# A change to a kernel

A Trainium2 kernel in raw Bass. Each change is traced through the code before it is run; then its result is given, and at the end why.

## The inputs

The reference program's inputs, by name, type and shape:

~~~text
x: float32 [8, 256, 512]
ctx_2048: float32 [8, 256, 512]
mask_BxSx4224_bf0: bool [8, 256, 1056]
mask_1xSxS2_ff0: float32 [1, 256, 256]
L0_xattn_wq: float32 [512, 512]
L0_xattn_wk: float32 [512, 512]
L0_xattn_wv: float32 [512, 512]
L0_xattn_wo: float32 [512, 512]
L0_ffn_gate_w: float32 [2048, 512]
L0_ffn_gate_b: float32 [2048]
L0_ffn_val_w: float32 [2048, 512]
L0_ffn_val_b: float32 [2048]
L0_ffn_out_w: float32 [512, 2048]
L0_ffn_out_b: float32 [512]
L1_xattn_Wq: float32 [512, 2048]
L1_xattn_bq: float32 [2048]
L1_xattn_Wk: float32 [512, 512]
L1_xattn_bk: float32 [512]
L1_xattn_Wv: float32 [512, 512]
L1_xattn_bv: float32 [512]
L1_xattn_Wo: float32 [2048, 512]
L1_xattn_qn_w: float32 [128]
L1_xattn_kn_w: float32 [128]
L1_ffn_router_w: float32 [8, 512]
L1_ffn_gate_w: float32 [8, 512, 352]
L1_ffn_up_w: float32 [8, 512, 352]
L1_ffn_down_w: float32 [8, 352, 512]
L1_ffn_s_gate_w: float32 [512, 704]
L1_ffn_s_gate_b: float32 [704]
L1_ffn_s_up_w: float32 [512, 704]
L1_ffn_s_up_b: float32 [704]
L1_ffn_s_down_w: float32 [704, 512]
L1_ffn_s_down_b: float32 [512]
~~~

## The kernel

This version passes the check below. Parts that the changes do not touch are left out, as marked.

~~~python
from contextlib import ExitStack
import concourse.bass as bass
from concourse import mybir
ALU = mybir.AluOpType
ACT = mybir.ActivationFunctionType
AX = mybir.AxisListType
F32 = mybir.dt.float32
F32R = mybir.dt.float32r
BF16 = mybir.dt.bfloat16
U32 = mybir.dt.uint32
P = 128
D = 512
KD = D // P
ROUND = 12582912.0
LN_EPS = 1e-5
def at(count):
    return count + 1
# ... lines 18 to 36 left out
        self.hi = ctx.enter_context(nc.sbuf_tensor(name + "_hi", shape, F32R))
        self.lo = ctx.enter_context(nc.sbuf_tensor(name + "_lo", shape, F32R))
# ... lines 39 to 49 left out
        self.hi = ctx.semaphore(name + "_hi_written")
        self.lo = ctx.semaphore(name + "_lo_written")
def layernorm_stats(dve, ctx_sems, X, stats, mv, tiles):
    s_stats, s_mv = ctx_sems
# ... lines 54 to 59 left out
    T = B * S // P
# ... lines 61 to 64 left out
        def sb(name, shape, dt=F32):
            return ctx.enter_context(nc.sbuf_tensor("a0_" + name, shape, dt))
        def sem(name):
            return ctx.semaphore("a0_" + name)
# ... lines 69 to 73 left out
        wq, wk, wv, wo = W
        wraw = [sb(f"wraw{j}", [P, KD, D]) for j in range(2)]
        stats = sb("stats", [P, T, 6])
        mv = sb("mv", [P, T, 2])
        std = sb("std", [P, T])
        rstd = sb("rstd", [P, T])
        xn = sb("xn", [P, QT, D])
        xT = pair("xT", [P, KD, S])
# ... lines 82 to 97 left out
        s_stats, s_mv, s_std, s_rstd = sem("stats"), sem("mean_var"), sem("std"), sem("rstd")
# ... lines 99 to 101 left out
        s_xn = sem("xn")
        tr, q, k, v, o, pt = (flow(n) for n in ("xT", "q", "k", "v", "o", "pT"))
        s_scores, s_nmax, s_exp, s_rden = sem("scores"), sem("nmax"), sem("exp"), sem("rden")
        s_proj, s_added = sem("projected"), sem("added")
# ... lines 106 to 222 left out
            def norm(i):
                for t in range(QT):
                    dve.tensor_scalar(xn[:, t:t + 1, :], X[:, bass.ds(i * QT + t, 1), :], mv[:, bass.ds(i * QT + t, 1), 0],
                                      rstd[:, bass.ds(i * QT + t, 1)], ALU.subtract, ALU.mult).then_inc(s_xn, 1)
# ... lines 227 to 381 left out
def bitlinear_weights(nc, banks, eps, ones, w_dram, wq, gamma):
# ... lines 383 to 385 left out
    C = FR // CH
    with Phase(nc) as ctx:
        def sb(name, shape, dt=F32):
            return ctx.enter_context(nc.sbuf_tensor("bw_" + name, shape, dt))
        def sem(name):
            return ctx.semaphore("bw_" + name)
        raw = [sb(f"raw{j}", [P, FR]) for j in range(N)]
        junk = sb("junk", [P, FR], BF16)
        magic = sb("magic", [P, 1])
# ... lines 395 to 398 left out
        s_magic, s_asum, s_tot, s_g, s_rg = (sem(n) for n in ("magic", "abs_sum", "total", "gamma", "rgamma"))
        s_sc, s_min, s_done = sem("scaled"), sem("min"), sem("ternary")
# ... lines 401 to 424 left out
        def _(dve):
            n = 0
            for j in range(N):
# ... lines 428 to 434 left out
                dve.tensor_scalar(raw[j][:], raw[j][:], rgamma[:, j:j + 1], ROUND, ALU.mult, ALU.add).then_inc(s_sc, 1)
                dve.wait_ge(s_sc, at(j + 1))
                dve.tensor_scalar(w, raw[j][:], ROUND, 1.0, ALU.subtract, ALU.min).then_inc(s_min, 1)
                dve.wait_ge(s_min, at(j + 1))
                dve.tensor_scalar(w, w, -1.0, None, ALU.max).then_inc(s_done, 1)
def ffn0(nc, banks, X, eps, ident, ones, w_dram, b_dram, T):
# ... lines 441 to 446 stand in the diff
        def sem(name):
            return ctx.semaphore("f0_" + name)
        wg, wv = (sb(n, [P, KD, H], BF16) for n in ("wg", "wv"))
# ... lines 450 to 498 stand in the diff
        def _(pool):
# ... lines 500 to 659 stand in the diff
                    last.then_inc(s_hT, 1)
            def down(t):
# ... lines 662 to 682 stand in the diff
    QT = S // P
    HD = P
    RMS_EPS = 1e-6
    with Phase(nc) as ctx:
        def sb(name, shape, dt=F32):
            return ctx.enter_context(nc.sbuf_tensor("kv_" + name, shape, dt))
        def sem(name):
            return ctx.semaphore("kv_" + name)
        wk, wv = (Pair(ctx, nc, "kv_" + n, [P, KD, D]) for n in ("wk", "wv"))
# ... lines 692 to 694 left out
        bv = sb("bv", [P, D])
        stats = sb("stats", [P, T, 6])
        mv = sb("mv", [P, T, 2])
        std, rstd = sb("std", [P, T]), sb("rstd", [P, T])
        xn = sb("xn", [P, QT, D])
# ... lines 700 to 708 left out
        tb, kb, ktb, vb = banks[0:2], banks[2:4], banks[4:6], banks[6:8]
        s_const = sem("constants")
        s_small, s_w, s_whi, s_wlo, s_wn = (sem(n) for n in ("small_loaded", "w_loaded", "w_hi", "w_lo", "norm_weight"))
        s_stats, s_mv, s_std, s_rstd = sem("stats"), sem("mean_var"), sem("std"), sem("rstd")
        s_c, s_chi, s_clo = [sem(f"ctxT{j}_loaded") for j in range(2)], sem("ctxT_hi"), sem("ctxT_lo")
        s_xn = sem("xn")
        tr = Flow(ctx, nc, "kv_xT")
        s_k, s_kf, s_ksq, s_krms, s_rk, s_kn, s_kt = (sem(n) for n in (
            "k_product", "k_biased", "k_squares_summed", "k_rms", "k_rrms", "k_normed", "k_transposed"))
        s_khi, s_klo, s_v, s_vf, s_vhi, s_vlo = (sem(n) for n in ("k_hi", "k_lo", "v_product", "v_biased", "v_hi", "v_lo"))
# ... lines 719 to 894 left out
    C = NB * S
    NC = B // NB
    HG = 4
    CT = C // P
# ... lines 899 to 902 left out
        def sb(name, shape, dt=F32):
            return ctx.enter_context(nc.sbuf_tensor("a1_" + name, shape, dt))
        def sem(name):
            return ctx.semaphore("a1_" + name)
        def pair(name, shape):
            return Pair(ctx, nc, "a1_" + name, shape)
        wq, wo = pair("wq", [P, KD, HG * HD]), pair("wo", [P, HG, D])
# ... lines 910 to 924 left out
        qb, scb, ptb, ob, ssb = banks[0:2], banks[2:4], banks[4:6], banks[6], banks[7]
# ... lines 926 to 928 left out
        s_k, s_v = ([sem(f"{n}{j}_loaded") for j in range(2)] for n in "KV")
# ... lines 930 to 933 left out
        s_out, s_added = sem("out"), sem("added")
# ... lines 935 to 1020 left out
            def transposed(u):
                for b in range(NB):
                    act.wait_ge(ft.mm, at(u * NB + b + 1))
                    act.activation(pT[b].hi[:], ptb[b][:].rearrange("p (k s) -> p k s", k=QT), ACT.Copy).then_inc(ft.hi, 1)
# ... lines 1025 to 1081 left out
            def transposed(u):
                for b in range(NB):
                    dve.wait_ge(ft.hi, at(u * NB + b + 1))
                    dve.tensor_tensor(pT[b].lo[:], ptb[b][:].rearrange("p (k s) -> p k s", k=QT), f32(pT[b].hi[:]),
                                      ALU.subtract).then_inc(ft.lo, 1)
# ... lines 1087 to 1089 left out
            def add(n, c):
                for t in range(CT):
                    dve.wait_ge(s_out, at(n * CT + t + 1))
                    row = X[:, c * CT + t, :]
                    dve.tensor_tensor(row, row, ptb[t % 2][:], ALU.add).then_inc(s_added, 1)
# ... lines 1095 to 1217 left out
def router_shared(nc, banks, X, eps, ident, ones, weight, slot, tile_expert, token, rw_dram, sdb_dram, gw_dram, uw_dram,
                  dw_dram, gb_dram, ub_dram, xn_dram, table_dram, E0, T, E, I, NT, TT):
    TOP = 2
    C = 512
    NC = T * P // C
    CT = C // P
    MT = [(m, min(P, I - m)) for m in range(0, I, P)]
    M = len(MT)
    full, tail = I // P, MT[-1][1]
    with Phase(nc) as ctx:
        def sb(name, shape, dt=F32):
            return ctx.enter_context(nc.sbuf_tensor("r_" + name, shape, dt))
        def sem(name):
            return ctx.semaphore("r_" + name)
        wg, wu = (Pair(ctx, nc, f"r_{n}", [P, KD, I]) for n in ("wg", "wu"))
        wd = Pair(ctx, nc, "r_wd", [P, M, D])
        graw, uraw, draw = sb("graw", [P, KD, I]), sb("uraw", [P, KD, I]), sb("draw", [P, M, D])
        gbias, ubias = sb("gbias", [P, 1, M]), sb("ubias", [P, 1, M])
        sg = [sb(f"sg{j}", [P, C]) for j in range(2)]
        hf = [sb(f"hf{j}", [P, C]) for j in range(2)]
        h = Pair(ctx, nc, "r_h", [P, M, C])
# ... lines 1239 to 1244 stand in the diff
        std, rstd = sb("std", [P, T]), sb("rstd", [P, T])
        xn = [sb(f"xn{j}", [P, D]) for j in range(CT)]
# ... lines 1247 to 1250 left out
        before = sb("before", [P, P])
# ... lines 1252 to 1258 left out
        logits = sb("logits", [P, T, E])
# ... lines 1260 to 1267 left out
        gb, ub, yb, tb = banks[0:2], banks[2:4], banks[4:6], banks[6:8]
        s_ld, s_w, s_const = sem("loaded"), sem("w_loaded"), sem("constants")
        s_whi, s_wlo, s_rw = sem("w_hi"), sem("w_lo"), sem("router_weight_lo")
        s_stats, s_mv, s_std, s_rstd = sem("stats"), sem("mean_var"), sem("std"), sem("rstd")
        s_xn, s_bias = sem("xn"), sem("bias_added")
# ... lines 1273 to 1278 stand in the diff
        s_cnt, s_before, s_step, s_pos = (sem(n) for n in ("counted", "sums_before", "slot_steps", "positions"))
        s_xst = [sem(f"xn{j}_stored") for j in range(CT)]
# ... lines 1281 to 1285 left out
        def _(sp):
            src = lambda w: w[E0].rearrange("(k p) n -> p k n", p=P)
# ... lines 1288 to 1301 left out
        def _(pool):
# ... lines 1303 to 1306 left out
            pool.iota(ids[:], pattern=[[P, T]], base=0, channel_multiplier=1).then_inc(s_const, 1)
# ... lines 1308 to 1313 stand in the diff
                pool.wait_ge(s_whi, at(n + 1))
                pool.tensor_tensor(w.lo[:], raw[:], f32(w.hi[:]), ALU.subtract).then_inc(s_wlo, 1)
            pool.wait_ge(s_whi, at(3))
            pool.tensor_tensor(wd.lo[:, 0:full, :], draw[:, 0:full, :], f32(wd.hi[:, 0:full, :]), ALU.subtract)
# ... lines 1318 to 1325 stand in the diff
            for t in range(T):
                for n in range(TOP):
                    pool.indirect_dma_start(out=table_dram, out_offset=bass.IndirectOffsetOnAxis(
# ... lines 1329 to 1333 left out
        def _(act):
            def transposed(c):
                for t in chunk(c):
                    act.wait_ge(tr.mm, at(t + 1))
                    act.activation(xT.hi[:, :, t * P:(t + 1) * P], tb[t % 2][:].rearrange("p (k s) -> p k s", k=KD),
                                   ACT.Copy).then_inc(tr.hi, 1)
            def hidden(c, m):
                n = c * M + m
                q = n % 2
                r = slice(0, MT[m][1])
                act.wait_ge(s_g, at(n + 1))
                act.wait_ge(s_h, at(max(n - 1, 0)))
                act.activation(sg[q][r, :], gb[q][r, :], ACT.Silu, bias=gbias[r, 0, m:m + 1]).then_inc(s_sg, 1)
                act.wait_ge(s_h, at(n + 1))
# ... lines 1348 to 1371 stand in the diff
            def norm(c):
                for t in chunk(c):
                    if c:
                        dve.wait_ge(tr.mm, at(t - CT + 1))
                        dve.wait_ge(s_xst[t % CT], at(t // CT * 16))
                    dve.tensor_scalar(xn[t % CT][:], X[:, t, :], mv[:, t, 0:1], rstd[:, t:t + 1], ALU.subtract,
                                      ALU.mult).then_inc(s_xn, 1)
            def transposed(c):
                for t in chunk(c):
                    dve.wait_ge(tr.hi, at(t + 1))
# ... lines 1382 to 1394 stand in the diff
                r = slice(0, MT[m][1])
                dve.wait_ge(s_sg, at(n + 1))
                dve.wait_ge(s_u, at(n + 1))
                dve.wait_ge(s_lo, at(max(n - 1, 0)))
                dve.scalar_tensor_tensor(hf[q][r, :], ub[q][r, :], ubias[r, 0, m:m + 1], sg[q][r, :], ALU.add,
                                         ALU.mult).then_inc(s_h, 1)
                dve.wait_ge(s_hi, at(n + 1))
                dve.tensor_tensor(h.lo[r, m, :], hf[q][r, :], f32(h.hi[r, m, :]), ALU.subtract).then_inc(s_lo, 1)
            def add(t):
                dve.wait_ge(s_y, at(t + 1))
                dve.wait_ge(s_bias, at(t + 1))
                dve.tensor_tensor(X[:, t, :], X[:, t, :], yb[t % 2][:], ALU.add).then_inc(s_add, 1)
            steps = [0]
            def step(ins):
                ins.then_inc(s_step, 1)
# ... lines 1410 to 1416 stand in the diff
                                  ALU.subtract).then_inc(s_sub, 1)
# ... lines 1418 to 1485 left out
            dve.tensor_tensor(rw2[:, :, E:2 * E], rw[:], f32(rw2[:, :, 0:E]), ALU.subtract).then_inc(s_rw, 1)
            layernorm_stats(dve, (s_stats, s_mv), X, stats, mv, T)
            dve.wait_ge(s_std, at(1))
            dve.reciprocal(rstd[:], std[:]).then_inc(s_rstd, 1)
            dve.wait_ge(s_rstd, at(1))
            norm(0)
            transposed(0)
# ... lines 1493 to 1499 stand in the diff
            add(1)
            which()
# ... lines 1502 to 1508 stand in the diff
            hidden(1, 2)
# ... lines 1510 to 1512 left out
            hidden(2, 0)
            experts_of_tiles()
            hidden(2, 1)
# ... lines 1516 to 1523 left out
        def _(pe):
            def transpose(t):
                pe.wait_ge(s_xn, at(t + 1))
                if t >= 2:
                    pe.wait_ge(tr.lo, at(t - 1))
# ... lines 1529 to 1549 stand in the diff
                m0, mn = MT[m]
                if n == 0:
                    pe.wait_ge(s_wlo, at(2))
                for w, dst, s_free, s_done in ((wg, gb, s_sg, s_g), (wu, ub, s_h, s_u)):
                    pe.wait_ge(s_free, at(max(n - 1, 0)))
# ... lines 1555 to 1558 left out
            def down(c, t, ms):
# ... lines 1560 to 1562 left out
                cols = slice(t % CT * P, (t % CT + 1) * P)
# ... lines 1564 to 1568 left out
            def downs(c):
                t = c * CT
                for ms in (range(M - 1), range(M - 1, M)):
                    down(c, t, ms)
# ... lines 1573 to 1587 stand in the diff
                pe.matmul(tb[b][:, 0:T * E], w[:], cnt[:].rearrange("p t e -> p (t e)"), start=True,
                          stop=True).then_inc(s_before, 1)
            hidden(1, 1)
            hidden(1, 2)
            downs(1)
            for c in range(2, NC):
# ... lines 1594 to 1596 left out
def routed_experts(nc, banks, ident, tile_expert, token, gw_dram, uw_dram, dw_dram, xn_dram, y_dram, E, I, NT, TT):
    CT = TT // P
    MT = [(m, min(P, I - m)) for m in range(0, I, P)]
    M = len(MT)
    full, tail = I // P, MT[-1][1]
    with Phase(nc) as ctx:
        def sb(name, shape, dt=F32):
            return ctx.enter_context(nc.sbuf_tensor("m_" + name, shape, dt))
        def sem(name):
            return ctx.semaphore("m_" + name)
        wg, wu = ([Pair(ctx, nc, f"m_{n}{j}", [P, KD, I]) for j in range(2)] for n in ("wg", "wu"))
        wd = [Pair(ctx, nc, f"m_wd{j}", [P, M, D]) for j in range(2)]
        graw, uraw = ([sb(f"{n}{j}", [P, KD, I]) for j in range(2)] for n in ("graw", "uraw"))
# ... lines 1610 to 1612 left out
        xT = Pair(ctx, nc, "m_xT", [P, KD, TT])
        sg, hf = ([sb(f"{n}{j}", [P, TT]) for j in range(2)] for n in ("sg", "hf"))
        h = Pair(ctx, nc, "m_h", [P, M, TT])
        y = [sb(f"y{j}", [P, D]) for j in range(CT)]
        gb, ub, tb, yb = banks[0:2], banks[2:4], banks[4:6], banks[6:8]
# ... lines 1618 to 1620 left out
        tr = Flow(ctx, nc, "m_xT")
        s_g, s_sg, s_u, s_h, s_hi, s_lo, s_y, s_yc = (sem(n) for n in (
            "gate", "silu", "up", "h", "h_hi", "h_lo", "down", "y_copied"))
# ... lines 1624 to 1700 left out
            def transposed(t):
                for c in range(CT):
                    act.wait_ge(tr.mm, at(t * CT + c + 1))
                    act.activation(xT.hi[:, :, c * P:(c + 1) * P], tb[c][:].rearrange("p (k s) -> p k s", k=KD),
                                   ACT.Copy).then_inc(tr.hi, 1)
# ... lines 1706 to 1740 left out
            def transposed(t):
                for c in range(CT):
                    dve.wait_ge(tr.hi, at(t * CT + c + 1))
                    cols = slice(c * P, (c + 1) * P)
                    dve.tensor_tensor(xT.lo[:, :, cols], tb[c][:].rearrange("p (k s) -> p k s", k=KD),
                                      f32(xT.hi[:, :, cols]), ALU.subtract).then_inc(tr.lo, 1)
# ... lines 1747 to 1781 left out
            def transposed(t, j):
                pe.wait_ge(s_x[j], (t - j) * 16 + 16 * CT)
                for c in range(CT):
                    for k in range(KD):
                        last = pe.transpose(tb[c][:, k * P:(k + 1) * P], xg[j * CT + c][:, k * P:(k + 1) * P], ident[:])
                    last.then_inc(tr.mm, 1)
# ... lines 1788 to 1824 left out
    C = 512
    NC = T * P // C
    CT = C // P
    MT = [(m, min(P, I - m)) for m in range(0, I, P)]
    M = len(MT)
    with Phase(nc) as ctx:
        def sb(name, shape, dt=F32):
            return ctx.enter_context(nc.sbuf_tensor("e_" + name, shape, dt))
        def sem(name):
            return ctx.semaphore("e_" + name)
        wg, wu = ([Pair(ctx, nc, f"e_{n}{j}", [P, KD, I]) for j in range(2)] for n in ("wg", "wu"))
        wd = [Pair(ctx, nc, f"e_wd{j}", [P, M, D]) for j in range(2)]
        xT = Pair(ctx, nc, "e_xT", [P, KD, 2 * C])
        xn = [sb(f"xn{j}", [P, D]) for j in range(2)]
        yg = [[sb(f"yg{j}{n}", [P, D]) for n in range(TOP)] for j in range(2)]
        graw, uraw = ([sb(f"{n}{j}", [P, KD, I]) for j in range(2)] for n in ("graw", "uraw"))
        draw = [sb(f"draw{j}", [P, M, D]) for j in range(2)]
        gbias, ubias = sb("gbias", [P, E, M]), sb("ubias", [P, E, M])
        sg = [sb(f"sg{j}", [P, C]) for j in range(2)]
        hf = [sb(f"hf{j}", [P, C]) for j in range(2)]
        h = Pair(ctx, nc, "e_h", [P, M, C])
        gb, ub, yb = banks[0:2], banks[2:4], banks[4:8]
        s_small, s_whi, s_wlo, s_comb, s_out = (sem(n) for n in (
            "biases_loaded", "w_hi", "w_lo", "combined", "stored"))
        s_raw = [sem(f"w{e}_loaded") for e in range(E)]
        s_xn = [sem(f"xn{j}_loaded") for j in range(2)]
        s_yg = [[ctx.queue_semaphore(f"e_y{j}{n}_gathered") for n in range(TOP)] for j in range(2)]
        tr = Flow(ctx, nc, "e_xT")
        s_g, s_sg, s_u, s_h, s_hi, s_lo, s_y, s_add = (sem(n) for n in (
            "gate", "silu", "up", "h", "h_hi", "h_lo", "down", "added"))
# ... lines 1855 to 1920 left out
            def transposed(c):
                for t in range(c * CT, (c + 1) * CT):
                    act.wait_ge(tr.mm, at(t + 1))
                    act.activation(xT.hi[:, :, ring(t)], yb[t % 2][:].rearrange("p (k s) -> p k s", k=KD),
                                   ACT.Copy).then_inc(tr.hi, 1)
# ... lines 1926 to 1946 left out
            def transposed(c):
                for t in range(c * CT, (c + 1) * CT):
                    dve.wait_ge(tr.hi, at(t + 1))
                    cols = ring(t)
                    dve.tensor_tensor(xT.lo[:, :, cols], yb[t % 2][:].rearrange("p (k s) -> p k s", k=KD),
                                      f32(xT.hi[:, :, cols]), ALU.subtract).then_inc(tr.lo, 1)
# ... lines 1953 to 2024 left out
    T = B * S // P
    with ExitStack() as ctx:
        X = ctx.enter_context(nc.sbuf_tensor("X", [P, T, D], F32))
        eps = ctx.enter_context(nc.sbuf_tensor("eps", [P, 1], F32))
        ident = ctx.enter_context(nc.sbuf_tensor("ident", [P, P], F32))
        ones = ctx.enter_context(nc.sbuf_tensor("ones", [P, P], F32))
        banks = [ctx.enter_context(nc.psum_tensor(f"bank{j}", [P, 512], F32)) for j in range(8)]
        s_const = ctx.enter_context(nc.semaphore("constants"))
        s_out = ctx.enter_context(nc.semaphore("stored"))
# ... lines 2034 to 2096 left out
    E, _, I = g("L1_ffn_gate_w").shape
# ... lines 2098 to 2133 left out
~~~

## The check

Each version is built for the chip and then run in the instruction-level simulator with its race detector on. The run must end, and the outputs must be finite and agree with the reference within bounds. A version can fail by a data race, a semaphore race, a deadlock, NaN or inf, wrong values, a read of memory that it has not written, or a refusal by the build. The simulator fills memory that was never written with NaN and refuses most reads of bytes that still belong to an earlier tile.

## Change 1, to the kernel above

~~~diff
--- before.py
+++ after.py
@@ -441,6 +441,9 @@
     H = w_dram[0].shape[2]
     NH = H // 512
     KH = H // P
+    GT = 4
+    HALF = H // 2
+    NR = 6
     with Phase(nc) as ctx:
         def sb(name, shape, dt=F32):
             return ctx.enter_context(nc.sbuf_tensor("f0_" + name, shape, dt))
@@ -450,49 +453,51 @@
         wo = sb("wo", [P, KH, D], BF16)
         gamma = sb("gamma", [P, 3])
         bitlinear_weights(nc, banks, eps, ones, w_dram, (wg, wv, wo), gamma)
-        bg, bv = (sb(n, [P, H]) for n in ("bg", "bv"))
+        bv = sb("bv", [P, H])
         bo = sb("bo", [P, D])
+        graw = sb("graw", [NR, H])
+        grest = sb("grest", [NR, H])
+        gb6 = sb("gb6", [NR, H], BF16)
         identb = sb("identb", [P, P], BF16)
         stats = sb("stats", [P, T, 6])
         mv = sb("mv", [P, T, 2])
         std = sb("std", [P, T])
         rstd = sb("rstd", [P, T])
-        xn = sb("xn", [P, D])
-        xr = sb("xr", [P, D])
-        xq = sb("xq", [P, D], BF16)
-        xqT = sb("xqT", [P, KD, P], BF16)
-        ax = sb("ax", [P, T])
-        rx = sb("rx", [P, T])
-        sx = sb("sx", [P, T])
-        sg = sb("sg", [P, 2, T])
-        g = sb("g", [P, 2, 512])
-        gs = sb("gs", [P, 2, 512])
-        vv = sb("vv", [P, 2, 512])
-        h = sb("h", [P, H])
+        xn = [sb(f"xn{j}", [P, GT, D]) for j in range(2)]
+        xr = [sb(f"xr{j}", [P, D]) for j in range(2)]
+        xq = [sb(f"xq{j}", [P, D], BF16) for j in range(2)]
+        xqT = [sb(f"xqT{j}", [P, KD, P], BF16) for j in range(3)]
+        ax, qx, sx, sg, sv, rg = (sb(n, [P, T]) for n in ("ax", "qx", "sx", "sg", "sv", "rg"))
+        r6 = sb("r6", [P, T, NR], BF16)
+        rrest = sb("rrest", [P, T])
+        rT = [sb(f"rT{j}", [NR, P], BF16) for j in range(3)]
+        gs = [sb(f"gs{j}", [P, 512]) for j in range(2)]
+        vv = [sb(f"vv{j}", [P, 512]) for j in range(2)]
+        h = [sb(f"h{j}", [P, H]) for j in range(2)]
         hr = sb("hr", [P, H])
         hq = sb("hq", [P, H], BF16)
-        hqT = sb("hqT", [P, KH, P], BF16)
-        ah, rh, sh, so = (sb(n, [P, 1]) for n in ("ah", "rh", "sh", "so"))
+        hqT = [sb(f"hqT{j}", [P, KH, P], BF16) for j in range(2)]
+        ahalf = sb("ahalf", [P, T, 2])
+        ah, qh, sh, so = (sb(n, [P, T]) for n in ("ah", "qh", "sh", "so"))
         magic = sb("magic", [P, 1])
         gb, vb = banks[0:2], banks[2:4]
         hb = [b[:].bitcast(BF16) for b in banks[4:6]]
         xb, ob = banks[6][:].bitcast(BF16), banks[7]
-        s_b = sem("biases_loaded")
-        s_id = sem("constants")
+        s_b, s_id, s_gpart, s_gb6 = sem("biases_loaded"), sem("constants"), sem("gate_bias_parts"), sem("gate_bias_rows")
         s_stats, s_mv, s_std, s_rstd = sem("stats"), sem("mean_var"), sem("std"), sem("rstd")
-        s_xn, s_ax, s_axc, s_rx, s_sx, s_sgv, s_xr, s_xq = (sem(n) for n in (
-            "xn", "absmax_x", "absmax_x_clipped", "rx", "sx", "sg", "x_rounded", "xq"))
-        s_bo = sem("out_bias_added")
-        s_xT, s_xTc = sem("xqT_product"), sem("xqT_copied")
-        s_g, s_gb, s_gs, s_v, s_vb, s_h = (sem(n) for n in ("gate", "gate_biased", "silu", "val", "val_biased", "h"))
-        s_ah, s_ahc, s_rh, s_sh, s_so, s_hr, s_hq = (sem(n) for n in (
-            "absmax_h", "absmax_h_clipped", "rh", "sh", "so", "h_rounded", "hq"))
+        s_xn, s_ax, s_qx, s_sx, s_sg, s_rg, s_rp = (sem(n) for n in (
+            "xn", "absmax_x", "step_x", "scale_x", "product_scales", "gate_rscale", "gate_rscale_parts"))
+        s_xr, s_xq, s_xT, s_rT, s_xTc, s_bo = (sem(n) for n in (
+            "x_rounded", "xq", "xqT_product", "rT_product", "xqT_copied", "out_bias_added"))
+        s_g, s_gs, s_v, s_vv, s_h = (sem(n) for n in ("gate", "silu", "val", "val_biased", "h"))
+        s_half, s_ah, s_qh, s_sh, s_so, s_hr, s_hq = (sem(n) for n in (
+            "absmax_half", "absmax_h", "step_h", "scale_h", "out_scale", "h_rounded", "hq"))
         s_hT, s_hTc, s_out, s_added = sem("hqT_product"), sem("hqT_copied"), sem("out"), sem("added")
         ctx.start()
         block = ctx.enter_context(nc.Block())
         @block.sync
         def _(sp):
-            sp.dma_start(bg[:], b_dram[0].partition_broadcast(P)).then_inc(s_b, 16)
+            sp.dma_start(graw[:], b_dram[0].partition_broadcast(NR)).then_inc(s_b, 16)
             sp.dma_start(bv[:], b_dram[1].partition_broadcast(P)).then_inc(s_b, 16)
             sp.dma_start(bo[:], b_dram[2].partition_broadcast(P)).then_inc(s_b, 16)
         @block.gpsimd
@@ -500,160 +505,209 @@
             pool.memset(magic[:], ROUND).then_inc(s_id, 1)
             pool.tensor_copy(identb[:], ident[:]).then_inc(s_id, 1)
             pool.wait_ge(s_b, at(48))
-            def out_bias(t):
-                pool.wait_ge(s_xn, at(t + 1))
-                row = X[:, bass.ds(t, 1), :]
-                pool.tensor_tensor(row, row, bo[:].rearrange("p (a n) -> p a n", a=1), ALU.add).then_inc(s_bo, 1)
-            def hidden(t):
+            for n in range(T):
                 for j in range(NH):
-                    pool.wait_ge(s_vb, at(t * NH + j + 1))
-                    pool.wait_ge(s_gs, at(t * NH + j + 1))
-                    if j == 0:
-                        pool.wait_ge(s_hr, at(t))
-                    pool.tensor_tensor(h[:, j * 512:(j + 1) * 512], vv[:, j % 2, :], gs[:, j % 2, :],
+                    u = n * NH + j
+                    pool.wait_ge(s_vv, at(u + 1))
+                    pool.wait_ge(s_gs, at(u + 1))
+                    if n >= 2:
+                        pool.wait_ge(s_hr, at(n - 1))
+                    pool.tensor_tensor(h[n % 2][:, j * 512:(j + 1) * 512], vv[u % 2][:], gs[u % 2][:],
                                        ALU.mult).then_inc(s_h, 1)
-            out_bias(0)
-            out_bias(1)
-            hidden(0)
-            with pool.Fori(0, T - 2) as t:
-                out_bias(t + 2)
-                hidden(t + 1)
-            hidden(T - 1)
+                pool.wait_ge(s_xn, at(n + 1))
+                pool.tensor_tensor(X[:, n, :], X[:, n, :], bo[:], ALU.add).then_inc(s_bo, 1)
         @block.scalar
         def _(act):
+            def round_x(t):
+                act.wait_ge(s_sx, at(t // GT + 1))
+                act.wait_ge(s_xq, at(max(t - 1, 0)))
+                act.activation(xr[t % 2][:], xn[t // GT % 2][:, t % GT, :], ACT.Identity, bias=magic[:],
+                               scale=sx[:, t:t + 1]).then_inc(s_xr, 1)
+            def xT_copy(t):
+                if t >= 3:
+                    act.wait_ge(s_v, at((t - 2) * NH))
+                act.wait_ge(s_rT, at(t + 1))
+                act.activation(rT[t % 3][:], xb[0:NR, D:D + P], ACT.Copy)
+                act.activation(xqT[t % 3][:], xb[:, 0:D].rearrange("p (k s) -> p k s", k=KD), ACT.Copy).then_inc(s_xTc, 1)
+            def silu(t, j):
+                u = t * NH + j
+                act.wait_ge(s_g, at(u + 1))
+                act.wait_ge(s_h, at(max(u - 1, 0)))
+                act.activation(gs[u % 2][:], gb[u % 2][:], ACT.Silu, scale=sg[:, t:t + 1]).then_inc(s_gs, 1)
+            def round_h(t):
+                act.wait_ge(s_sh, at(t + 1))
+                act.wait_ge(s_hq, at(t))
+                act.activation(hr[:], h[t % 2][:], ACT.Identity, bias=magic[:], scale=sh[:, t:t + 1]).then_inc(s_hr, 1)
+            def hT_copy(t):
+                for j in range(2):
+                    act.wait_ge(s_hT, at(t * 2 + j + 1))
+                    if t >= 2:
+                        act.wait_ge(s_out, at(t - 1))
+                    act.activation(hqT[t % 2][:, 8 * j:8 * j + 8, :], hb[j][:].rearrange("p (k s) -> p k s", k=8),
+                                   ACT.Copy).then_inc(s_hTc, 1)
             act.wait_ge(s_mv, at(T))
             act.activation(std[:], mv[:, :, 1], ACT.Sqrt, bias=eps[:]).then_inc(s_std, 1)
             act.wait_ge(s_id, at(2))
-            def xT_copy(t):
-                act.wait_ge(s_xT, at(t + 1))
-                act.wait_ge(s_v, at(t * NH))
-                act.activation(xqT[:], xb[:, 0:D].rearrange("p (k s) -> p k s", k=KD), ACT.Copy).then_inc(s_xTc, 1)
-            def silu(t):
-                for j in range(NH):
-                    act.wait_ge(s_gb, at(t * NH + j + 1))
-                    act.wait_ge(s_h, at(t * NH + max(j - 1, 0)))
-                    act.activation(gs[:, j % 2, :], g[:, j % 2, :], ACT.Silu).then_inc(s_gs, 1)
-            def h_round(t):
-                act.wait_ge(s_sh, at(t + 1))
-                act.wait_ge(s_hq, at(t))
-                act.activation(hr[:], h[:], ACT.Identity, bias=magic[:], scale=sh[:]).then_inc(s_hr, 1)
-            def hT_copy(t):
-                for j in range(2):
-                    act.wait_ge(s_hT, at(t * 2 + j + 1))
-                    if j == 0:
-                        act.wait_ge(s_out, at(t))
-                    act.activation(hqT[:, 8 * j:8 * j + 8, :], hb[j][:].rearrange("p (k s) -> p k s", k=8),
-                                   ACT.Copy).then_inc(s_hTc, 1)
+            round_x(0)
+            round_x(1)
             xT_copy(0)
-            silu(0)
             xT_copy(1)
-            h_round(0)
-            with act.Fori(0, T - 2) as t:
-                silu(t + 1)
-                hT_copy(t)
-                xT_copy(t + 2)
-                h_round(t + 1)
-            silu(T - 1)
-            hT_copy(T - 2)
-            h_round(T - 1)
-            hT_copy(T - 1)
+            for n in range(T + 1):
+                if n < T:
+                    silu(n, 0)
+                if n >= 1:
+                    round_h(n - 1)
+                if n < T:
+                    silu(n, 1)
+                if n + 2 < T:
+                    round_x(n + 2)
+                if n < T:
+                    silu(n, 2)
+                    silu(n, 3)
+                if n >= 1:
+                    hT_copy(n - 1)
+                if n + 2 < T:
+                    xT_copy(n + 2)
         @block.vector
         def _(dve):
+            def norm(t):
+                if t >= 2 * GT:
+                    dve.wait_ge(s_xr, at(t // GT * GT - GT))
+                dve.tensor_scalar(xn[t // GT % 2][:, t % GT, :], X[:, t, :], mv[:, t, 0:1], rstd[:, t:t + 1], ALU.subtract,
+                                  ALU.mult).then_inc(s_xn, 1)
+            def largest(g):
+                dve.wait_ge(s_xn, at((g + 1) * GT))
+                dve.tensor_reduce(ax[:, g * GT:(g + 1) * GT], xn[g % 2][:], AX.X, ALU.max,
+                                  apply_absolute_value=True).then_inc(s_ax, 1)
+            def scales(g):
+                c = slice(g * GT, (g + 1) * GT)
+                dve.wait_ge(s_ax, at(g + 1))
+                dve.tensor_scalar(qx[:, c], ax[:, c], 1e-5, 1.0 / 127, ALU.max, ALU.mult).then_inc(s_qx, 1)
+                dve.wait_ge(s_qx, at(g + 1))
+                dve.reciprocal(sx[:, c], qx[:, c]).then_inc(s_sx, 1)
+                dve.tensor_scalar(sg[:, c], qx[:, c], gamma[:, 0:1], None, ALU.mult).then_inc(s_sg, 1)
+                dve.tensor_scalar(sv[:, c], qx[:, c], gamma[:, 1:2], None, ALU.mult).then_inc(s_sg, 1)
+                dve.wait_ge(s_sg, at(2 * g + 2))
+                dve.reciprocal(rg[:, c], sg[:, c]).then_inc(s_rg, 1)
+                dve.wait_ge(s_rg, at(g + 1))
+                dve.tensor_copy(r6[:, c, 0:2], rg[:, c].unsqueeze(2).broadcast_to([P, GT, 2])).then_inc(s_rp, 1)
+                dve.tensor_copy(r6[:, c, 3], rg[:, c]).then_inc(s_rp, 1)
+                dve.wait_ge(s_rp, at(5 * g + 2))
+                dve.tensor_tensor(rrest[:, c], rg[:, c], r6[:, c, 0], ALU.subtract).then_inc(s_rp, 1)
+                dve.wait_ge(s_rp, at(5 * g + 3))
+                dve.tensor_copy(r6[:, c, 2:5:2], rrest[:, c].unsqueeze(2).broadcast_to([P, GT, 2])).then_inc(s_rp, 1)
+                dve.wait_ge(s_rp, at(5 * g + 4))
+                dve.tensor_tensor(r6[:, c, 5], rrest[:, c], r6[:, c, 4], ALU.subtract).then_inc(s_rp, 1)
+            def quantised_x(t):
+                dve.wait_ge(s_xr, at(t + 1))
+                dve.wait_ge(s_xT, at(max(t - 1, 0)))
+                dve.tensor_scalar(xq[t % 2][:], xr[t % 2][:], ROUND, 127.0, ALU.subtract, ALU.min).then_inc(s_xq, 1)
+            def val(t, j):
+                u = t * NH + j
+                dve.wait_ge(s_v, at(u + 1))
+                dve.wait_ge(s_h, at(max(u - 1, 0)))
+                dve.scalar_tensor_tensor(vv[u % 2][:], vb[u % 2][:], sv[:, t:t + 1], bv[:, j * 512:(j + 1) * 512],
+                                         ALU.mult, ALU.add).then_inc(s_vv, 1)
+            def largest_half(t, i):
+                dve.wait_ge(s_h, at(t * NH + NH // 2 * (i + 1)))
+                dve.tensor_reduce(ahalf[:, t, i:i + 1], h[t % 2][:, i * HALF:(i + 1) * HALF], AX.X, ALU.max,
+                                  apply_absolute_value=True).then_inc(s_half, 1)
+            def scale_h(t):
+                c = slice(t, t + 1)
+                dve.wait_ge(s_half, at(2 * t + 2))
+                dve.tensor_tensor(ah[:, c], ahalf[:, t, 0:1], ahalf[:, t, 1:2], ALU.max).then_inc(s_ah, 1)
+                dve.wait_ge(s_ah, at(t + 1))
+                dve.tensor_scalar(qh[:, c], ah[:, c], 1e-5, 1.0 / 127, ALU.max, ALU.mult).then_inc(s_qh, 1)
+                dve.wait_ge(s_qh, at(t + 1))
+                dve.reciprocal(sh[:, c], qh[:, c]).then_inc(s_sh, 1)
+                dve.tensor_scalar(so[:, c], qh[:, c], gamma[:, 2:3], None, ALU.mult).then_inc(s_so, 1)
+            def quantised_h(t):
+                dve.wait_ge(s_hr, at(t + 1))
+                dve.wait_ge(s_hT, at(2 * t))
+                dve.tensor_scalar(hq[:], hr[:], ROUND, 127.0, ALU.subtract, ALU.min).then_inc(s_hq, 1)
+            def add(t):
+                dve.wait_ge(s_out, at(t + 1))
+                dve.wait_ge(s_bo, at(t + 1))
+                dve.wait_ge(s_so, at(t + 1))
+                dve.scalar_tensor_tensor(X[:, t, :], ob[:], so[:, t:t + 1], X[:, t, :], ALU.mult,
+                                         ALU.add).then_inc(s_added, 1)
             layernorm_stats(dve, (s_stats, s_mv), X, stats, mv, T)
             dve.wait_ge(s_std, at(1))
             dve.reciprocal(rstd[:], std[:]).then_inc(s_rstd, 1)
             dve.wait_ge(s_rstd, at(1))
+            for t in range(GT):
+                norm(t)
+            largest(0)
+            scales(0)
+            quantised_x(0)
+            quantised_x(1)
             dve.wait_ge(s_b, at(48))
-            def quantise_x(t):
-                col = bass.ds(t, 1)
-                dve.tensor_scalar(xn[:].rearrange("p (a n) -> p a n", a=1), X[:, col, :], mv[:, col, 0], rstd[:, col],
-                                  ALU.subtract, ALU.mult).then_inc(s_xn, 1)
-                dve.wait_ge(s_xn, at(t + 1))
-                dve.tensor_reduce(ax[:, col], xn[:], AX.X, ALU.max, apply_absolute_value=True).then_inc(s_ax, 1)
-                dve.wait_ge(s_ax, at(t + 1))
-                dve.tensor_scalar(ax[:, col], ax[:, col], 1e-5, None, ALU.max).then_inc(s_axc, 1)
-                dve.wait_ge(s_axc, at(t + 1))
-                dve.reciprocal(rx[:, col], ax[:, col]).then_inc(s_rx, 1)
-                for n in range(2):
-                    dve.tensor_scalar(sg[:, n, col], ax[:, col], gamma[:, n:n + 1], 1.0 / 127, ALU.mult,
-                                      ALU.mult).then_inc(s_sgv, 1)
-                dve.wait_ge(s_rx, at(t + 1))
-                dve.tensor_scalar(sx[:, col], rx[:, col], 127.0, None, ALU.mult).then_inc(s_sx, 1)
-                dve.wait_ge(s_sx, at(t + 1))
-                dve.tensor_scalar(xr[:], xn[:], sx[:, col], ROUND, ALU.mult, ALU.add).then_inc(s_xr, 1)
-                dve.wait_ge(s_xr, at(t + 1))
-                dve.wait_ge(s_xT, at(t))
-                dve.tensor_scalar(xq[:], xr[:], ROUND, 127.0, ALU.subtract, ALU.min).then_inc(s_xq, 1)
-            def hidden(t):
-                dve.wait_ge(s_sgv, at(2 * t + 2))
-                for j in range(NH):
-                    cols = slice(j * 512, (j + 1) * 512)
-                    for n, (s_in, src, dst, b, s_free, s_done) in enumerate(((s_g, gb, g, bg, s_gs, s_gb),
-                                                                             (s_v, vb, vv, bv, s_h, s_vb))):
-                        dve.wait_ge(s_in, at(t * NH + j + 1))
-                        dve.wait_ge(s_free, at(t * NH + max(j - 1, 0)))
-                        dve.scalar_tensor_tensor(dst[:, j % 2, :], src[j % 2][:], sg[:, n, bass.ds(t, 1)], b[:, cols],
-                                                 ALU.mult, ALU.add).then_inc(s_done, 1)
-            def quantise_h(t):
-                dve.wait_ge(s_h, at(t * NH + NH))
-                dve.tensor_reduce(ah[:], h[:], AX.X, ALU.max, apply_absolute_value=True).then_inc(s_ah, 1)
-                dve.wait_ge(s_ah, at(t + 1))
-                dve.tensor_scalar(ah[:], ah[:], 1e-5, None, ALU.max).then_inc(s_ahc, 1)
-                dve.wait_ge(s_ahc, at(t + 1))
-                dve.reciprocal(rh[:], ah[:]).then_inc(s_rh, 1)
-                dve.wait_ge(s_rh, at(t + 1))
-                dve.tensor_scalar(sh[:], rh[:], 127.0, None, ALU.mult).then_inc(s_sh, 1)
-            def quantised_h(t):
-                dve.wait_ge(s_hr, at(t + 1))
-                dve.wait_ge(s_hT, at(2 * t))
-                dve.tensor_scalar(hq[:], hr[:], ROUND, 127.0, ALU.subtract, ALU.min).then_inc(s_hq, 1)
-                dve.wait_ge(s_added, at(t))
-                dve.tensor_scalar(so[:], ah[:], gamma[:, 2:3], 1.0 / 127, ALU.mult, ALU.mult).then_inc(s_so, 1)
-            def add(t):
-                dve.wait_ge(s_out, at(t + 1))
-                dve.wait_ge(s_bo, at(t + 1))
-                dve.wait_ge(s_so, at(t + 1))
-                row = X[:, bass.ds(t, 1), :]
-                dve.scalar_tensor_tensor(row, ob[:].rearrange("p (a n) -> p a n", a=1), so[:], row, ALU.mult,
-                                         ALU.add).then_inc(s_added, 1)
-            quantise_x(0)
-            quantise_x(1)
-            hidden(0)
-            quantise_h(0)
-            quantised_h(0)
-            with dve.Fori(0, T - 2) as t:
-                quantise_x(t + 2)
-                hidden(t + 1)
-                quantise_h(t + 1)
-                add(t)
-                quantised_h(t + 1)
-            hidden(T - 1)
-            quantise_h(T - 1)
-            add(T - 2)
-            quantised_h(T - 1)
-            add(T - 1)
+            dve.tensor_copy(gb6[:], graw[:]).then_inc(s_gpart, 1)
+            dve.wait_ge(s_gpart, at(1))
+            dve.tensor_tensor(grest[:], graw[:], gb6[:], ALU.subtract).then_inc(s_gpart, 1)
+            dve.wait_ge(s_gpart, at(2))
+            dve.tensor_copy(gb6[0:3, :], grest[0:3, :]).then_inc(s_gpart, 1)
+            dve.wait_ge(s_gpart, at(3))
+            dve.tensor_tensor(gb6[0:1, :], grest[0:1, :], gb6[0:1, :], ALU.subtract).then_inc(s_gb6, 1)
+            for n in range(T + 3):
+                g, i = n // GT, n % GT
+                ahead = n + GT < T
+                if n < T:
+                    val(n, 0)
+                if n >= 3:
+                    add(n - 3)
+                if ahead and i == 0:
+                    norm((g + 1) * GT)
+                    norm((g + 1) * GT + 1)
+                if n < T:
+                    val(n, 1)
+                if ahead and i == 0:
+                    norm((g + 1) * GT + 2)
+                    norm((g + 1) * GT + 3)
+                if ahead and i == 1:
+                    largest(g + 1)
+                if 1 <= n <= T:
+                    quantised_h(n - 1)
+                if n < T:
+                    val(n, 2)
+                    largest_half(n, 0)
+                if n + 2 < T:
+                    quantised_x(n + 2)
+                if n < T:
+                    val(n, 3)
+                if ahead and i == 1:
+                    scales(g + 1)
+                if n < T:
+                    largest_half(n, 1)
+                    scale_h(n)
         @block.tensor
         def _(pe):
-            pe.wait_ge(s_id, at(2))
             def xT(t):
                 pe.wait_ge(s_xq, at(t + 1))
                 pe.wait_ge(s_xTc, at(t))
                 for c in range(KD):
-                    last = pe.transpose(xb[:, c * P:(c + 1) * P], xq[:, c * P:(c + 1) * P], identb[:])
+                    last = pe.transpose(xb[:, c * P:(c + 1) * P], xq[t % 2][:, c * P:(c + 1) * P], identb[:])
                 last.then_inc(s_xT, 1)
+                pe.wait_ge(s_rp, at(t // GT * 5 + 5))
+                pe.transpose(xb[0:NR, D:D + P], r6[:, t, :], identb[:]).then_inc(s_rT, 1)
             def up(t):
                 pe.wait_ge(s_xTc, at(t + 1))
                 for j in range(NH):
-                    for w, dst, s_free, s_done in ((wg, gb, s_gb, s_g), (wv, vb, s_vb, s_v)):
-                        pe.wait_ge(s_free, at(t * NH + max(j - 1, 0)))
-                        for c in range(KD):
-                            last = pe.matmul(dst[j % 2][:], xqT[:, c, :], w[:, c, j * 512:(j + 1) * 512],
-                                             start=c == 0, stop=c == KD - 1)
-                        last.then_inc(s_done, 1)
+                    u = t * NH + j
+                    cols = slice(j * 512, (j + 1) * 512)
+                    pe.wait_ge(s_gs, at(max(u - 1, 0)))
+                    pe.matmul(gb[u % 2][:], rT[t % 3][:], gb6[:, cols], start=True, stop=False)
+                    for c in range(KD):
+                        last = pe.matmul(gb[u % 2][:], xqT[t % 3][:, c, :], wg[:, c, cols], start=False, stop=c == KD - 1)
+                    last.then_inc(s_g, 1)
+                    pe.wait_ge(s_vv, at(max(u - 1, 0)))
+                    for c in range(KD):
+                        last = pe.matmul(vb[u % 2][:], xqT[t % 3][:, c, :], wv[:, c, cols], start=c == 0, stop=c == KD - 1)
+                    last.then_inc(s_v, 1)
             def hT(t):
                 pe.wait_ge(s_hq, at(t + 1))
+                pe.wait_ge(s_hTc, at(t * 2))
                 for j in range(2):
-                    pe.wait_ge(s_hTc, at(t * 2))
                     for c in range(8):
                         last = pe.transpose(hb[j][:, c * P:(c + 1) * P], hq[:, (8 * j + c) * P:(8 * j + c + 1) * P],
                                             identb[:])
@@ -662,21 +716,21 @@
                 pe.wait_ge(s_hTc, at(t * 2 + 2))
                 pe.wait_ge(s_added, at(t))
                 for c in range(KH):
-                    last = pe.matmul(ob[:], hqT[:, c, :], wo[:, c, :], start=c == 0, stop=c == KH - 1)
+                    last = pe.matmul(ob[:], hqT[t % 2][:, c, :], wo[:, c, :], start=c == 0, stop=c == KH - 1)
                 last.then_inc(s_out, 1)
+            pe.wait_ge(s_id, at(2))
             xT(0)
-            up(0)
             xT(1)
-            with pe.Fori(0, T - 2) as t:
-                up(t + 1)
-                hT(t)
-                xT(t + 2)
-                down(t)
-            up(T - 1)
-            hT(T - 2)
-            down(T - 2)
-            hT(T - 1)
-            down(T - 1)
+            pe.wait_ge(s_gb6, at(1))
+            for n in range(T + 2):
+                if n < T:
+                    up(n)
+                if 1 <= n <= T:
+                    hT(n - 1)
+                if n + 2 < T:
+                    xT(n + 2)
+                if n >= 2:
+                    down(n - 2)
 def keys_values1(nc, banks, X, eps, ident, ones, xT, ctxT_dram, wk_dram, wv_dram, bk_dram, bv_dram, qn_dram, kn_dram,
                  k_dram, v_dram, B, S, G):
     T = B * S // P
@@ -1239,6 +1293,8 @@
         xT = Pair(ctx, nc, "r_xT", [P, KD, T * P])
         rw = sb("rw", [P, KD, E])
         rw2 = sb("rw2", [P, KD, 2 * E], F32R)
+        fold = sb("fold", [2 * E, E])
+        lg = [sb(f"lg{j}", [2 * E, C]) for j in range(2)]
         sdb = sb("sdb", [P, D])
         stats = sb("stats", [P, T, 6])
         mv = sb("mv", [P, T, 2])
@@ -1273,6 +1329,7 @@
         tr = Flow(ctx, nc, "r_xT")
         s_g, s_sg, s_u, s_h, s_hi, s_lo, s_y, s_add = (sem(n) for n in (
             "gate", "silu", "up", "h", "h_hi", "h_lo", "down", "added"))
+        s_lg, s_lgc, s_fold = sem("logit_rows"), sem("logit_rows_copied"), sem("fold")
         s_log, s_logc, s_nmax, s_sub, s_exp, s_top, s_at = (sem(n) for n in (
             "logits", "logits_copied", "nmax", "sub", "exp", "top", "at"))
         s_atf, s_sum, s_rsum, s_hot, s_comb = (sem(n) for n in ("atf", "sum", "rsum", "hot", "combine"))
@@ -1308,6 +1365,7 @@
             pool.affine_select(out=before[:], in_=ones[:], compare_op=ALU.is_gt, fill=0.0, base=0,
                                pattern=[[1, P]], channel_multiplier=-1).then_inc(s_const, 1)
             pool.memset(zeros[:], 0).then_inc(s_const, 1)
+            pool.tensor_tensor(fold[:], ident[0:2 * E, 0:E], ident[0:2 * E, E:2 * E], ALU.add).then_inc(s_fold, 1)
             pool.wait_ge(s_const, at(5))
             pool.dma_start(table_dram.rearrange("(p c) a -> p (c a)", p=P), zeros[:]).then_inc(s_zero, 16)
             for n, (w, raw) in enumerate(((wg, graw), (wu, uraw))):
@@ -1318,8 +1376,8 @@
             r = (slice(0, tail), full)
             pool.tensor_tensor(wd.lo[r], draw[r], f32(wd.hi[r]), ALU.subtract).then_inc(s_wlo, 1)
             pool.wait_ge(s_ld, at(64))
+            pool.wait_ge(s_xn, at(T))
             for t in range(T):
-                pool.wait_ge(s_xn, at(t + 1))
                 pool.tensor_tensor(X[:, t, :], X[:, t, :], sdb[:], ALU.add).then_inc(s_bias, 1)
             pool.wait_ge(s_zero, 16)
             pool.wait_ge(s_pos, at(1))
@@ -1348,24 +1406,31 @@
                 if m == 0:
                     act.wait_ge(s_y, at(c * CT))
                 act.activation(h.hi[r, m, :], hf[q][r, :], ACT.Copy).then_inc(s_hi, 1)
+            def logit_rows(c):
+                act.wait_ge(s_lg, at(c + 1))
+                act.wait_ge(s_log, at(max(c - 1, 0)))
+                act.activation(lg[c % 2][:], yb[0][0:2 * E, :], ACT.Copy).then_inc(s_lgc, 1)
             act.wait_ge(s_ld, at(64))
             act.activation(rw2[:, :, 0:E], rw[:], ACT.Copy).then_inc(s_rw, 1)
             act.wait_ge(s_w, at(64))
             act.activation(wg.hi[:], graw[:], ACT.Copy).then_inc(s_whi, 1)
+            act.wait_ge(s_mv, at(T))
+            act.activation(std[:], mv[:, :, 1], ACT.Sqrt, bias=eps[:]).then_inc(s_std, 1)
             act.activation(wu.hi[:], uraw[:], ACT.Copy).then_inc(s_whi, 1)
+            transposed(0)
             act.activation(wd.hi[:, 0:full, :], draw[:, 0:full, :], ACT.Copy)
             r = (slice(0, tail), full)
             act.activation(wd.hi[r], draw[r], ACT.Copy).then_inc(s_whi, 1)
-            act.wait_ge(s_mv, at(T))
-            act.activation(std[:], mv[:, :, 1], ACT.Sqrt, bias=eps[:]).then_inc(s_std, 1)
-            transposed(0)
             for m in range(M):
+                logit_rows(m)
                 hidden(0, m)
                 transposed(m + 1)
+            logit_rows(M)
+            hidden(1, 0)
             act.wait_ge(s_sub, at(1))
             act.activation(ex[:], logits[:], ACT.Exp).then_inc(s_exp, 1)
             for c in range(1, NC):
-                for m in range(M):
+                for m in range(c == 1, M):
                     hidden(c, m)
         @block.vector
         def _(dve):
@@ -1382,13 +1447,10 @@
                     cols = slice(t * P, (t + 1) * P)
                     dve.tensor_tensor(xT.lo[:, :, cols], tb[t % 2][:].rearrange("p (k s) -> p k s", k=KD),
                                       f32(xT.hi[:, :, cols]), ALU.subtract).then_inc(tr.lo, 1)
-                    if t > c * CT:
-                        logit(t - 1)
-                logit(t)
-            def logit(t):
-                dve.wait_ge(s_log, at(t + 1))
-                dve.tensor_reduce(logits[:, t, :], yb[t % 2][:, 0:2 * E].rearrange("p (a e) -> p e a", a=2), AX.X,
-                                  ALU.add).then_inc(s_logc, 1)
+            def logit(c):
+                dve.wait_ge(s_log, at(c + 1))
+                dve.tensor_copy(logits[:, c * CT:(c + 1) * CT, :],
+                                yb[1][:, 0:CT * E].rearrange("p (t e) -> p t e", t=CT)).then_inc(s_logc, 1)
             def hidden(c, m):
                 n = c * M + m
                 q = n % 2
@@ -1410,7 +1472,7 @@
                 steps[0] += 1
                 dve.wait_ge(s_step, at(steps[0]))
             def shifted():
-                dve.wait_ge(s_logc, at(T))
+                dve.wait_ge(s_logc, at(NC))
                 dve.tensor_reduce(nmax[:], logits[:], AX.X, ALU.max).then_inc(s_nmax, 1)
                 dve.wait_ge(s_nmax, at(1))
                 dve.tensor_tensor(logits[:], logits[:], nmax[:].unsqueeze(2).broadcast_to([P, T, E]),
@@ -1493,7 +1555,10 @@
             for m in range(M):
                 norm(m + 1)
                 hidden(0, m)
+                logit(m)
                 transposed(m + 1)
+            hidden(1, 0)
+            logit(M)
             shifted()
             best()
             add(0)
@@ -1502,7 +1567,6 @@
             add(2)
             add(3)
             counts()
-            hidden(1, 0)
             a = scanned()
             hidden(1, 1)
             first_tiles(a)
@@ -1529,21 +1593,24 @@
                 for k in range(KD):
                     last = pe.transpose(tb[t % 2][:, k * P:(k + 1) * P], xn[t % CT][:, k * P:(k + 1) * P], ident[:])
                 last.then_inc(tr.mm, 1)
-            def logit(t):
-                pe.wait_ge(tr.lo, at(t + 1))
-                if t >= 2:
-                    pe.wait_ge(s_logc, at(t - 1))
-                cols = slice(t * P, (t + 1) * P)
+            def logit_rows(c):
+                pe.wait_ge(tr.lo, at((c + 1) * CT))
+                pe.wait_ge(s_lgc, at(c))
+                cols = slice(c * C, (c + 1) * C)
                 for k in range(KD):
-                    pe.matmul(yb[t % 2][:, 0:2 * E], xT.hi[:, k, cols], rw2[:, k, :], start=k == 0, stop=False)
-                    last = pe.matmul(yb[t % 2][:, 0:E], xT.lo[:, k, cols], rw2[:, k, 0:E], start=False, stop=k == KD - 1)
+                    pe.matmul(yb[0][0:2 * E, :], rw2[:, k, :], xT.hi[:, k, cols], start=k == 0, stop=False)
+                    last = pe.matmul(yb[0][0:E, :], rw2[:, k, 0:E], xT.lo[:, k, cols], start=False, stop=k == KD - 1)
+                last.then_inc(s_lg, 1)
+            def logit(c):
+                pe.wait_ge(s_lgc, at(c + 1))
+                pe.wait_ge(s_logc, at(c))
+                for t in range(CT):
+                    last = pe.matmul(yb[1][:, t * E:(t + 1) * E], lg[c % 2][:, t * P:(t + 1) * P], fold[:], start=True,
+                                     stop=True)
                 last.then_inc(s_log, 1)
             def transposed(c):
                 for t in chunk(c):
                     transpose(t)
-                    if t > c * CT:
-                        logit(t - 1)
-                logit(t)
             def hidden(c, m):
                 n = c * M + m
                 q = n % 2
@@ -1573,15 +1640,20 @@
                     down(c, t + 1, ms)
                 down(c, t + 2, range(M))
                 down(c, t + 3, range(M))
+            transposed(0)
             pe.wait_ge(s_rw, at(2))
-            transposed(0)
+            pe.wait_ge(s_fold, at(1))
             for m in range(M):
+                logit_rows(m)
                 hidden(0, m)
+                logit(m)
                 transposed(m + 1)
-            pe.wait_ge(s_logc, at(T))
+            logit_rows(M)
+            hidden(1, 0)
+            logit(M)
+            pe.wait_ge(s_logc, at(NC))
             pe.wait_ge(s_wlo, at(3))
             downs(0)
-            hidden(1, 0)
             pe.wait_ge(s_cnt, at(1))
             pe.wait_ge(s_const, at(5))
             for b, w in enumerate((before, ones)):
~~~

### Trace

1. Hunks in order.
- ffn0 constants: GT=4, HALF, NR=6.
- ffn0 buffers: `bg` is replaced by graw/grest/gb6. xn, xr, xq, h and hqT become two deep, xqT and rT three deep. There are new scale columns and semaphores. The gate bias is loaded to 6 partitions.
- ffn0 engines: Fori loops become unrolled pipelines. The gate bias enters through a K=6 matmul into gb, and r6 is transposed into bank 6.
- router buffers: `fold`, `lg[2]`; semaphores s_lg, s_lgc, s_fold.
- router Pool: builds fold, and waits for all T norms before adding the bias.
- router ScalarE: std moves earlier, `logit_rows` is added, and `hidden(1, 0)` moves ahead of the Exp.
- router VectorE: logit is per chunk from yb[1], and `hidden(1, 0)` moves ahead of `logit(M)`.
- router TensorE: logit_rows goes into yb[0] and the fold matmul into yb[1]; `hidden(1, 0)` moves ahead of `logit(M)` and `downs(0)`.

2. ffn0 bias split. r6 columns 0, 1, 3 hold the high part, 2 and 4 the middle, 5 the low. gb6 rows 3, 4, 5 hold high, 1 and 2 middle, 0 low. Column by row this gives hi·lo, hi·mid, mid·mid, hi·hi, mid·hi, lo·hi. The sum is b/sg, and Silu rescales by sg. s_rp rises by 5 per group (2, 3, 4, 5 in the waits), matching `at(t // GT * 5 + 5)` on TensorE. The two gb6 rewrites each follow a s_gpart wait (2, 3). The arithmetic is right.

3. ffn0 bank 6. Is ScalarE's read of bank 6 into `rT[t % 3]` ordered before the next transpose, although it carries no increment? The following xqT copy increments s_xTc, and ScalarE is strict FIFO. TensorE waits `s_xTc, at(t)`. The bf16 transposes occupy columns 0:512 and 512:640 of 1024, and the act copy waits s_rT, which follows both. Ordered.

4. ffn0 slots.
- xqT/rT slot t%3: at t=3 ScalarE waits `s_v, at(4)`, so up(0) is complete.
- gb/vb: at u=2 the waits are s_gs and s_vv at(1).
- vv, gs: at u=2, s_h at(1).
- h: at n=2, s_hr at(1); round_h(0) itself follows both half maxima.
- hqT: at t=2, s_out at(1).
- xn: at t=8, s_xr at(4), so group 0 is rounded.
- hq: s_hT at(2t). ob: s_added at(t).

Each wait names the last user of its slot.

5. ffn0 cross-engine order, middle trip n=5. TensorE up(5) needs silu and val of (5,1). round_h(4) needs scale_h(4), issued on VectorE in trip 4. quantised_h(4) follows val(5,1), then hT(4), xT(7), down(3). down(3) needs hT_copy(3) from trip 4 and add(2) from VectorE trip 5, after val(5,0). quantised_x(7) needs round_x(7), after silu(5,1). round_x(6) uses group 1 scales, from VectorE trip 1. The last trips run add(T-1) at n=T+2 and down(T-1) at n=T+1. No cycle here.

6. Router fold. `fold` is two stacked identities of E rows. lg[2E, 512] as stationary slices K=2E, M=128 against fold gives hi+lo sums at yb[1][:, tE:]. Each start=True clears bits, not data, as the Trainium skill's PSUM page says, so the four column groups survive. s_fold is waited before use. yb[0] is guarded by `s_lgc, at(c)`, lg by `s_log, at(max(c-1,0))`, and yb[1] by `s_logc, at(c)`.

7. Router early order. ScalarE std now sits after wg.hi, and `transposed(0)` needs only norms and transposes. Pool produces wg.lo and wu.lo before its `s_xn, at(T)` wait, so hidden(0,0) on TensorE can pass. VectorE needs s_bias only at add(0), after all norms. The loop m=0..M-1 has the same order on the three engines: logit rows, hidden(0,m), logit, transposed(m+1). This part drains.

8. After the loop, the queues read:
- TensorE: `logit_rows(M)`, `hidden(1, 0)`, `logit(M)`, `pe.wait_ge(s_logc, at(NC))`, `pe.wait_ge(s_wlo, at(3))`, `downs(0)`.
- ScalarE: `logit_rows(M)`, `hidden(1, 0)`, then s_sub and Exp.
- VectorE: `hidden(1, 0)`, `logit(M)`, `shifted()`, `best()`, `add(0)`.

Question: can VectorE finish hidden(1,0) before any down has run? It computes hf, increments s_h to at(M+1), then executes `dve.wait_ge(s_hi, at(n + 1))` with n=M.

9. That s_hi increment comes from ScalarE's hidden(1,0). After its s_h wait stands `if m == 0: act.wait_ge(s_y, at(c * CT))`, which is s_y ≥ at(4) for c=1, CT=4. It protects the single h pair from being overwritten while chunk 0 is being projected down. s_y counts the down products of chunk 0, and these are issued only in `downs(0)`.

10. TensorE reaches `downs(0)` only after `s_logc, at(NC)`. The chunks 0..M are transposed, so NC is at least M+1. VectorE has issued M logit copies in the loop; the next, `logit(M)`, stands behind hidden(1,0). So s_logc stays at at(M), below at(NC). The cycle is: VectorE waits s_hi, ScalarE waits s_y, TensorE waits s_logc, VectorE has not reached logit(M).

11. Could any other path raise s_y or s_hi? s_y's earlier phases do not count, since each phase makes its own semaphores. The interior of down is left out, but no down is issued before the s_logc wait. In the version before, VectorE and TensorE both had hidden(1,0) after the logits and after `downs(0)` on TensorE, and ScalarE ran it after Exp, so the wait was met. Timing cannot change the new queue order.

12. Remaining places: the Pool bias wait and the later counts sit behind the blocked queues. ffn0 growth is moderate: roughly 180 KiB of the visible tiles including X, under about 208 KiB. No race or illegal operand stands out in the printed lines.

13. Weighing: the router cycle holds on every schedule, while ffn0 before it appears clean. The forecast is a hang in router_shared at hidden(1,0), with VectorE on s_hi, ScalarE on s_y and TensorE on s_logc.

Verdict before the run: it deadlocks (chance of passing: 3 in 100).

### Result

The version deadlocked.

~~~text
DeadlockException: Deadlock detected!
simulate(): machine quiescent with 20 timeline(s) still parked — deadlock:
  core 0 I-10527: parked on SemWait { wait: SyncWait { sync_type: semaphore, id: 143, ant_name: Some("r_positions"), wait_mode: sem_ge_imm, wait_value: Some(2), wait_reg: None }, receive_overhead_ns: 8 }
  core 0 I-10701: parked on SemWait { wait: SyncWait { sync_type: semaphore, id: 124, ant_name: Some("r_down"), wait_mode: sem_ge_imm, wait_value: Some(5), wait_reg: None }, receive_overhead_ns: 8 }
  core 0 I-10902: parked on SemWait { wait: SyncWait { sync_type: semaphore, id: 122, ant_name: Some("r_h_hi"), wait_mode: sem_ge_imm, wait_value: Some(5), wait_reg: None }, receive_overhead_ns: 7 }
[cut]
~~~

## Trying a fix

Steps 8 to 10 found this: `r_down` parked at 5 is `at(c * CT)` in ScalarE's hidden(1, 0). The message is cut. VectorE's hidden(1, 0) must follow logit(M) and the adds that likely free `yb` for downs(0); ScalarE's must follow Exp, on which best() likely waits.

~~~diff
--- before.py
+++ after.py
@@ -1427,9 +1427,8 @@
                 transposed(m + 1)
             logit_rows(M)
-            hidden(1, 0)
             act.wait_ge(s_sub, at(1))
             act.activation(ex[:], logits[:], ACT.Exp).then_inc(s_exp, 1)
             for c in range(1, NC):
-                for m in range(c == 1, M):
+                for m in range(M):
                     hidden(c, m)
         @block.vector
@@ -1558,5 +1557,4 @@
                 logit(m)
                 transposed(m + 1)
-            hidden(1, 0)
             logit(M)
             shifted()
@@ -1568,4 +1566,5 @@
             add(3)
             counts()
+            hidden(1, 0)
             a = scanned()
             hidden(1, 1)
~~~

TensorE keeps hidden(1, 0) early: it needs only `s_sg` and `s_h` at(2), from chunk 0. logit(M) then raises `s_logc` to at(NC), downs(0) runs beside Exp and the adds, and `s_y` reaches at(4) before VectorE needs `s_hi`. Each `hidden` call still occurs once per queue, and no space is added. The left-out waits in `down` and `best`, and values or races that the deadlock hid, are the remaining risk. Chance of passing: 88 in 100.

The patched version passed the check.

The pass confirms that the new queue order drains and that no later fault stopped the check; the patched version was not run on a chip. It cures the cycle and keeps the waits that guard `h`. It gives up the early `hidden(1, 0)` on VectorE and ScalarE, while TensorE keeps its own. What was said of `yb` and `best()` rests on left-out lines, and neither move was tested alone.

## Why change 1 failed

An in-order queue must not wait for something that depends on its own later work. The rule comes from the code, and the Trainium skill's PSUM page calls the ScalarE and VectorE queues strict FIFO and has TensorE's matmuls start and complete in program order, so a chip would hang too. Before the change, VectorE ran `hidden(1, 0)` after `counts()` and ScalarE ran it after Exp, so TensorE could issue `downs(0)` first.

The trace in hindsight. Steps 8 to 10 decided it: queue order, the `s_y` wait at c = 1, then `s_logc` short by one chunk. One side remark is false: step 12 puts the Pool bias wait behind the blocked queues. VectorE issues every norm, up to `norm(M)`, before `hidden(1, 0)`, so `s_xn, at(T)` is met, and the parked `r_positions` wait stands after the bias adds in Pool's queue. The verdict does not rest on it. Step 11 leans on the left-out body of `down` for where `s_y` is raised; the pass fits that reading. The patched version keeps the ffn0 rewrite and the `fold` path unchanged, so its pass settles the doubts of steps 2 to 6 for the simulator.

To carry over. When a block is moved earlier in several engines' queues, list every wait inside it, including conditional ones such as `if m == 0`, and follow each producer's queue back to check that it does not need work now queued behind the moved block.
